# A change to a kernel

A Trainium2 kernel in raw Bass. Each change is traced through the code before it is run; then its result is given, and at the end why.

## The inputs

From the reference program:

~~~python
kernel_name = 'mk_prb_d1_jaxref_r8_cf0fcd'
_drawn_inputs = setup_inputs
def setup_inputs(seed: int=0):
    np.random.seed(seed)
    _w = jnp.asarray
    def _L0_attn_setup():
        import jax, jax.numpy as jnp
        import numpy as np
        N_HEAD = 16
        NEG_INF = jnp.finfo(jnp.float32).min
        key = jax.random.key(seed)
        k1, k2, k3, k4 = jax.random.split(key, 4)
        B, T, C = (4, 256, 128)
        x = jax.random.normal(k1, (B, T, C), dtype=jnp.float32)
        w_attn = jax.random.normal(k2, (C, 3 * C), dtype=jnp.float32) * C ** (-0.5)
        w_proj = jax.random.normal(k3, (C, C), dtype=jnp.float32) * C ** (-0.5)
        decay_raw = jax.random.normal(k4, (N_HEAD,), dtype=jnp.float32)
        return {'x': x, 'w_attn': w_attn, 'w_proj': w_proj, 'decay_raw': decay_raw}
    _L0_attn_in = _L0_attn_setup()
    def _L0_ffn_setup():
        import jax, jax.numpy as jnp
        import numpy as np
        B, T, D = (2, 256, 128)
        E, DFF, TOPK = (8, 512, 2)
        TEMPERATURE = 1.0
        key = jax.random.key(seed)
        k_x, k_w1, k_w2, k_r = jax.random.split(key, 4)
        x = jax.random.normal(k_x, (B, T, D), dtype=jnp.float32)
        W1 = jax.random.normal(k_w1, (E, DFF, D), dtype=jnp.float32) * 0.02
        W2 = jax.random.normal(k_w2, (E, D, DFF), dtype=jnp.float32) * 0.02
        Wr = jax.random.normal(k_r, (E, D), dtype=jnp.float32) * 0.02
        return {'x': x, 'W1': W1, 'W2': W2, 'Wr': Wr}
    _L0_ffn_in = _L0_ffn_setup()
    _d = {'L0_attn_x': _L0_attn_in['x'], 'L0_attn_w_attn': _L0_attn_in['w_attn'], 'L0_attn_w_proj': _L0_attn_in['w_proj'], 'L0_attn_decay_raw': _L0_attn_in['decay_raw'], 'L0_ffn_W1': _L0_ffn_in['W1'], 'L0_ffn_W2': _L0_ffn_in['W2'], 'L0_ffn_Wr': _L0_ffn_in['Wr']}
    _x0 = _d['L0_attn_x']
    _d['L0_attn_x'] = jax.random.normal(jax.random.fold_in(jax.random.key(seed), 1), (8, 512, 128), dtype=_x0.dtype)
    del _x0
    return _d
def setup_inputs(seed=0):
    import zlib
    import numpy as np
    out = dict(_drawn_inputs(seed))
    spreads = {}
    factors = {}
    for name, (base, spread) in spreads.items():
        noise = np.random.default_rng([zlib.crc32(name.encode()), seed]).standard_normal(out[name].shape)
        drawn = base * np.exp(spread * noise) if base else spread * noise
        out[name] = jnp.asarray(drawn.astype(out[name].dtype))
    for name, factor in factors.items():
        out[name] = (out[name] * factor).astype(out[name].dtype)
    return out
~~~

## The kernel

This version passes the check below. Parts that the changes do not touch are left out, as marked.

~~~python
from contextlib import ExitStack
import concourse.bass as bass
from concourse import mybir
F32 = mybir.dt.float32
F32R = mybir.dt.float32r
I32 = mybir.dt.int32
U32 = mybir.dt.uint32
BF16 = mybir.dt.bfloat16
ALU = mybir.AluOpType
ACT = mybir.ActivationFunctionType
AX = mybir.AxisListType
P = 128
BATCH, SEQ, C = 8, 512, 128
HEADS = 16
HD = C // HEADS
QUADS = 4
QROWS = P // QUADS
GROUPS = HEADS // QUADS
NGROUP = BATCH * GROUPS
TILES = SEQ // P
NTILE = BATCH * TILES
EXPERTS, DFF = 8, 512
FT = DFF // P
EPS = 1e-5
SCALE = float(HD) ** -0.5
NEG = -3.0e38
KINDS = 6
HEAD_ROWS = KINDS * HD
STRIP = 2 * QROWS
UNITS = 10
# ... lines 31 to 39 left out
         11: {0: ("R16",)},
         12: {0: ("R17",)}}
# ... lines 42 to 56 stand in the diff
RING = 8
ROWS_LAG = 2
ROW = C + 2
TOKEN_ROW = 1 + ROW
NOWHERE = 1 << 20
WIDE = C + EXPERTS
NORM_PARTS = (slice(0, TILES), slice(TILES, 4 * TILES), slice(4 * TILES, 6 * TILES), slice(6 * TILES, NTILE))
VCOL = HD + 1
PAIR = 2
VSTEP = PAIR * VCOL
# ... lines 67 to 69 left out
FILLS = 7
# ... lines 71 to 75 left out
def score_place(tile, quad):
    pair, strip = quad // 2, quad % 2
# ... lines 78 to 82 left out
    return tuple(u for u in range(UNITS) if u not in act_units(c))
def units_done(units, c, ready):
    return sum(len(units(k)) for k in range(c)) + sum(u < ready for u in units(c))
def probs_place(tile, quad):
    pair, strip = quad // 2, quad % 2
# ... lines 88 to 90 left out
def slot_steps(n):
    steps = []
# ... lines 93 to 95 left out
    def per_batch(kind, phase):
        if (n - phase) % GROUPS == 0:
            b = (n - phase) // GROUPS
            if 0 <= b < BATCH and b >= {"XT": 2, "V": 1, "RB": 2, "XN": 2}.get(kind, 0 if kind in ("YT", "PJ") else 1):
                steps.append((kind, b * GROUPS - n))
    def route(i):
        for kind in ROUTE.get(n, {}).get(i, ()):
            steps.append((kind, 0))
# ... lines 104 to 110 stand in the diff
    if n == EXPERT_SLOT:
        steps += [("WL", 0, 2), ("MI", 0), ("MU", 0, 0)]
        for s in range(SLOTS):
            steps.append(("MD", 0, s))
# ... lines 115 to 117 left out
    if n == EXPERT_SLOT - 1:
        steps += [("WL", 0, 0), ("WL", 0, 1)]
    per_batch("XT", -4)
    per_batch("RB", -4)
    if n != 1:
# ... lines 123 to 129 stand in the diff
    per_batch("YT", 6)
    if n > 1:
        step("SA", n, NGROUP, (0, 1))
# ... lines 133 to 138 stand in the diff
    per_batch("QR", -2)
    step("TE", n - 1, NGROUP, 2, 4)
    if n == 1:
        step("SA", n, NGROUP, (0, 1))
    per_batch("KM", -3)
# ... lines 144 to 164 left out
    first = TILES + ROW_TILES * (n - FIRST_ROWS_SLOT)
# ... lines 166 to 168 left out
    if 0 <= pick < TOPK:
        steps.append(("SC", 0, pick, sum(SENDS[:k]), sum(SENDS[:k + 1])))
    steps.extend(("PA", 0, b) for b in SUMS.get(n, ()))
    if (n - 2) % PAIR == PAIR - 1:
# ... lines 173 to 188 stand in the diff
    for kind, d, *_ in PROLOGUE:
        if kind in MISC_KINDS:
# ... lines 191 to 196 left out
MISC = misc_uses()
class At:
    def __init__(self, c):
        self.c = c
    def groups(self, per, more=0):
        return per * self.c + more
    def pairs(self, more=0):
        return self.c // PAIR + more
    def batches(self, per, more=0):
        return per * (self.c // GROUPS) + more
    def misc(self, kind, more=0):
        return MISC[kind, self.c] + more
    def misc_before(self, kind, groups, more=0):
# ... lines 210 to 213 left out
    def ring(self, size):
        return self.c % size
    @property
    def parity(self):
        return self.c // GROUPS % 2
def run_prologue(steps):
    for kind, d, *more in PROLOGUE:
        if kind in steps:
            steps[kind](At(d), *more)
# ... lines 223 to 227 left out
def build(nc, x_in, w_attn, w_proj, decay_raw, w1t, w2t, out):
    with ExitStack() as ctx:
        def sb(name, shape, dt=F32):
            return ctx.enter_context(nc.sbuf_tensor(name, shape, dt))
        def sem(name):
            return ctx.enter_context(nc.semaphore(name))
# ... lines 234 to 237 left out
        k_dram, q_dram = (nc.dram_tensor(name, (2, HEADS * HEAD_ROWS, SEQ), BF16).ap() for name in ("k_dram", "q_dram"))
        picked_dram = nc.dram_tensor("picked_dram", (BATCH * SEQ * TOPK, C), F32).ap()
        ps1 = ctx.enter_context(nc.psum_tensor("ps1", [P, 4, 512], F32))
# ... lines 241 to 245 left out
        w_qkv = sb("w_qkv", [P, 3 * C + EXPERTS])
        w_q = sb("w_q", [P, C])
        wo = sb("wo", [P, C])
        decay = sb("decay", [P, HEADS])
        decay_in = sb("decay_in", [P, HEADS])
        dec_neg = sb("dec_neg", [P, HEADS])
        dec_abs = sb("dec_abs", [P, HEADS])
        dec_exp = sb("dec_exp", [P, HEADS])
# ... lines 254 to 258 left out
        xn_all = sb("xn_all", [P, NTILE, TOKEN_ROW])
# ... lines 260 to 267 left out
        value_cols = values[:, :, :, 0:HEADS * VSTEP].rearrange("p a t (h d) -> p a t h d", d=VSTEP)[:, :, :, :, VCOL:]
# ... lines 269 to 274 left out
        k_parts, q_parts = (sb(name, [P, 3, SEQ], BF16) for name in ("k_parts", "q_parts"))
        k_rows, q_rows = (sb(name, [P, 4, 2, SEQ], BF16) for name in ("k_rows", "q_rows"))
        row_max = sb("row_max", [P, 2, TILES, QUADS])
        scores = sb("scores", [P, 2, UNITS, SEQ])
        probs = sb("probs", [P, 2, UNITS, SEQ])
        early_part = probs[:, 1].rearrange("p u k -> p (u k)")
        dist, log_dist = early_part[:, 0:SEQ], early_part[:, (UNITS - 1) * SEQ:]
# ... lines 282 to 286 left out
        ones, before = (sb(name, [P, P], BF16) for name in ("ones", "before"))
        logits = sb("logits", [P, NTILE * EXPERTS])
# ... lines 289 to 325 left out
        decay_loaded = sem("decay_loaded")
        xt_full = sem("xt_full")
        xt_copied = sem("xt_copied")
        vo_free = sem("vo_free")
# ... lines 330 to 336 stand in the diff
        w_loaded = sem("w_loaded")
        less_act = sem("less_act")
        pool_consts = sem("pool_consts")
        w_q_ready = sem("w_q_ready")
# ... lines 341 to 344 left out
        var_ready = sem("var_ready")
        rstd_ready = sem("rstd_ready")
# ... lines 347 to 349 left out
        centred_full = sem("centred_full")
        centred_copied = sem("centred_copied")
        vl_full = sem("vl_full")
        vm_free = sem("vm_free")
# ... lines 354 to 359 left out
        misc_free = sem("misc_free")
# ... lines 361 to 364 left out
        q_written = sem("q_written")
        k_loaded = [sem(f"k_loaded{g}") for g in range(GROUPS)]
        q_loaded = [sem(f"q_loaded{g}") for g in range(GROUPS)]
# ... lines 368 to 395 left out
        picked_loaded = [sem(f"picked_loaded{b}") for b in range(BATCH)]
        dve_summed = sem("dve_summed")
        pool_summed = sem("pool_summed")
        ident_ready = sem("ident_ready")
        row_masks_step = sem("row_masks_step")
        gap_ready = sem("gap_ready")
        dve_init = sem("dve_init")
        act_init = sem("act_init")
# ... lines 404 to 417 stand in the diff
            return v_back[:].rearrange("p t k -> p (t k)")[0:NTILE // 2, n * P:(n + 1) * P]
        def wait_v_stored(eng, last):
            eng.wait_ge(v_stored[0], 16 * 5)
# ... lines 421 to 426 stand in the diff
            return ps1[:, 2] if kind == "QA" and at.c == 0 else psM[:]
        half, w2_rows = EXPERTS * DFF // 2, w2t.rearrange("e (f p) c -> p (e f) c", p=P)
        w2_parts = (
            (w2[:, :half].rearrange("p (f c) -> p f c", c=C), w2_rows[:, :EXPERTS * FT // 2]),
            (w2[:, half:].rearrange("p (f c) -> p f c", c=C), w2_rows[:, EXPERTS * FT // 2:]))
        def add_picked(engine, eng, batches, summed):
            def step(at, b):
# ... lines 434 to 437 left out
                if b < BATCH // 2:
                    eng.wait_ge(misc_free, MISC["PJ", b * GROUPS] + 1)
# ... lines 440 to 447 left out
        def part_rows(dst, at, some):
            return dst[at.parity].rearrange("(r k) s -> r k s", k=KINDS)[some]
        def head_rows(at, first):
# ... lines 451 to 456 stand in the diff
                def x_rows(b):
                    return x_in[b].rearrange("(t p) c -> p t c", p=P)
                sp.dma_start(x_all[:, 0:TILES, :], x_rows(0)).then_inc(first_x_loaded, 16)
                sp.dma_start(decay_in[:], decay_raw.rearrange("(a h) -> a h", a=1).broadcast_to([P, HEADS])
                             ).then_inc(decay_loaded, 16)
                sp.dma_start(w_qkv[:], w_attn).then_inc(w_loaded, 16)
                for n, (first, end) in enumerate(((1, 4), (4, BATCH))):
                    sp.dma_start(x_all[:, first * TILES:end * TILES, :],
                                 x_in[first:end].rearrange("b (t p) c -> p (b t) c", p=P)).then_inc(x_loaded[n], 16)
                sp.dma_start(wo[:], w_proj).then_inc(consts_dma, 16)
                def fill_step(at, n):
                    if n == 0:
                        sp.wait_ge(slot_table, 2)
                    first, end = n * SLOTS // FILLS, (n + 1) * SLOTS // FILLS
# ... lines 471 to 477 left out
                def values_store(at):
                    b = at.c // GROUPS
                    wait_staged(sp, b)
                    sp.dma_start(v_dram[b - 1], v_stage(b).rearrange("p t k -> p (t k)")
                                 ).then_inc(v_stored[max(0, b - 5)], 16)
# ... lines 483 to 486 left out
                def scales_load(at):
# ... lines 488 to 491 left out
                    if b >= 3:
                        sp.wait_ge(misc_full, at.misc_before("PJ", 3 * GROUPS, 1))
# ... lines 494 to 505 left out
                def keys_write(at, part=1):
                    sp.wait_ge(misc_free, at.misc("KA", 1))
                    some = head_rows(at, part)
                    rows = part_rows(k_dram, at, some)
                    for first, n in ((0, 3), (3, 2), (5, 1)):
# ... lines 511 to 528 stand in the diff
                    if at.c == 0:
# ... lines 530 to 542 stand in the diff
                    sp.dma_start(xt[:, at.parity, :],
                                 xt_dram[bass.ds(at.batches(1, -2), 1)].rearrange("b p s -> p (b s)")
                                 ).then_inc(xt_loaded, 16)
                before_slots = {"KW": keys_write, "QW": queries_write, "KD": keys_load, "QD": queries_load,
                                "XS": xt_store, "VS": values_store, "RO": rstd_store, "RB": scales_load}
# ... lines 548 to 554 left out
                def expert_loads(at, part):
                    if part == 0:
                        sp.wait_ge(rows_sent, 16 * TOPK * NTILE)
                        for dst, src in w2_parts:
                            sp.dma_start(dst, src).then_inc(w2_dma, 16)
# ... lines 560 to 564 left out
                    sp.wait_ge(p1_free, (EXPERT_SLOT - 2 + part) * UNITS)
# ... lines 566 to 582 left out
                for b in (0, 1, 4, 5, 6, 2, 3, 7):
                    if b in DVE_BATCHES:
                        sp.wait_ge(dve_summed, TOPK * (DVE_BATCHES.index(b) + 1))
                        sp.wait_ge(misc_free, MISC["PJ", b * GROUPS] + 1)
                    else:
                        sp.wait_ge(pool_summed, TOPK * (POOL_BATCHES.index(b) + 1))
                    sp.dma_start(out[b].rearrange("(t p) c -> p t c", p=P),
                                 x_all[:, b * TILES:(b + 1) * TILES, :]).then_inc(out_stored, 16)
                sp.wait_ge(out_stored, 16 * BATCH)
                sp.wait_ge(xt_loaded, 16 * (BATCH - 2))
            @block.gpsimd
            def _(pool):
# ... lines 595 to 602 left out
                nc.gpsimd.affine_select(out=ident[:], in_=ident[:], compare_op=ALU.is_equal, fill=0.0, base=0,
                                        pattern=[[-1, P]], channel_multiplier=1).then_inc(ident_ready, 1)
                pool.wait_ge(ident_ready, 1)
                nc.gpsimd.tensor_scalar(centre, ident[:], 1.0, -1.0 / C, ALU.mult, ALU.add).then_inc(centre_ready, 1)
                nc.gpsimd.iota(dist[:], pattern=[[-1, SEQ]], base=SEQ - P, channel_multiplier=1,
                               allow_small_or_imprecise_dtypes=True).then_inc(ident_ready, 1)
                nc.gpsimd.iota(rank[:], pattern=[[-1, EXPERTS]], base=EXPERTS, channel_multiplier=0,
                               allow_small_or_imprecise_dtypes=True).then_inc(ident_ready, 1)
                nc.gpsimd.affine_select(out=before[:], in_=ones[:], compare_op=ALU.is_ge, fill=0.0, base=-1,
                                        pattern=[[1, P]], channel_multiplier=-1).then_inc(ident_ready, 1)
# ... lines 613 to 617 left out
                def rstd_step(at):
                    n = at.c
                    tiles = NORM_PARTS[n]
                    pool.wait_ge(var_ready, 3 * n + 3)
# ... lines 622 to 627 stand in the diff
                def logits_step(at):
# ... lines 629 to 638 stand in the diff
                def causal_step(at):
                    g = at.c
                    pool.wait_ge(wdist_ready, (g + 1) * QUADS)
                    w = wdist[:, g * QUADS:(g + 1) * QUADS, SEQ - P:]
# ... lines 643 to 646 left out
                def less_step(at, i):
                    r = at.ring(2)
                    for strip in range(2):
# ... lines 650 to 652 left out
                        pool.wait_ge(p1_free, at.groups(UNITS, u + 1))
                        for k, (col, tile) in enumerate(P1_TILES[i]):
                            quad = 2 * (k if i == 2 else i // 3) + strip
                            part = scores[:, r, u, col:col + (tile + 1) * P]
# ... lines 657 to 659 left out
                def send_step(at, pick, first, end):
                    if first == 0:
# ... lines 662 to 664 left out
                        pool.wait_ge(rows_normal, NTILE - TILES)
                    for t in range(first, end):
                        nc.gpsimd.indirect_dma_start(
                            out=rows_dram, out_offset=bass.IndirectOffsetOnAxis(ap=xn_all[:, t, 0:1].bitcast(U32), axis=0),
                            in_=xn_all[:, t, 1:], in_offset=None).then_inc(rows_sent, 16)
# ... lines 670 to 681 left out
            def _(act):
                act.wait_ge(dve_init, 2)
                nc.scalar.activation(dec_exp[:], dec_abs[:], ACT.Exp, scale=-1.0).then_inc(act_init, 1)
                act.wait_ge(act_init, 1)
                nc.scalar.activation(dec_log[:], dec_exp[:], ACT.Ln, bias=1.0).then_inc(act_init, 1)
                act.wait_ge(dve_init, 3)
                nc.scalar.activation(log_dist, dist, ACT.Ln, bias=1.0).then_inc(act_init, 1)
# ... lines 689 to 695 left out
                def xt_copy(at):
                    b = at.c // GROUPS
                    act.wait_ge(xt_full, b + 1)
                    nc.scalar.activation(xt_start(b), xt_bank(b), ACT.Copy).then_inc(xt_copied, 1)
# ... lines 700 to 711 stand in the diff
                def gap_step(at):
                    act.wait_ge(gates_step, GAP_STEP)
                    nc.scalar.activation(gap_exp, gap_exp, ACT.Exp).then_inc(gap_ready, 1)
                def counts_copy(at):
                    act.wait_ge(misc_full, at.misc("CT", 1))
                    nc.scalar.activation(counts[:].rearrange("p t e -> p (t e)"), psM[:, 0:(NTILE + 1) * EXPERTS], ACT.Copy
                                         ).then_inc(misc_free, 1)
                def less_act_step(at, units):
                    r = at.ring(2)
                    for u in units:
                        act.wait_ge(p1_free, at.groups(UNITS, u + 1))
                        part, pair = scores[:, r, u, :], u // (UNITS // 2)
                        quad = 2 * pair + u % 2
                        nc.scalar.activation(part, part, ACT.Identity, scale=-1.0,
                                             bias=row_max[:, r, TILES - 1, quad:quad + 1]).then_inc(less_act, 1)
                def hi_step(kind, parts, written, first_written):
                    def step(at):
                        act.wait_ge(misc_full, at.misc(kind, 1))
# ... lines 730 to 733 left out
                        nc.scalar.activation(parts[:, 0], parts_bank(kind, at), ACT.Copy).then_inc(hi_ready, 1)
                    return step
                def mid_step(kind, number, parts):
                    def step(at):
                        act.wait_ge(rest_ready, at.batches(2, number))
                        nc.scalar.activation(parts[:, 1], parts_bank(kind, at), ACT.Copy).then_inc(mid_ready, 1)
                    return step
                def v_step(at):
                    act.wait_ge(v_loaded, at.batches(16))
                    act.wait_ge(rstd_ready, 4)
                    act.wait_ge(pv_full, at.groups(1, -GROUPS))
                    for t in range(TILES):
                        tile = at.batches(TILES, t)
                        last = nc.scalar.activation(value_cols[:, at.parity, t, :, 0:HD],
                                                    v_back[:, t, 0:C].rearrange("p (h d) -> p h d", d=HD),
                                                    ACT.Copy, scale=rstd[:, tile:tile + 1])
                    last.then_inc(values_ready, 1)
# ... lines 751 to 763 stand in the diff
                        nc.scalar.activation(probs[:, at.ring(2), w, :], psT[:, w % 2], ACT.Exp, scale=-1.0
                                             ).then_inc(exp_ready, 1)
                def hidden_step(at, s):
                    s += 1
                    act.wait_ge(up_full, s + 1)
                    if s >= 2:
                        act.wait_ge(down_full, s - 1)
# ... lines 771 to 777 stand in the diff
                run_slots(parts)
# ... lines 779 to 792 stand in the diff
                    dve.wait_ge(stats_ready, n + 1)
                    even, odd = stats[:, tiles, 0:3], stats[:, tiles, 3:6]
# ... lines 795 to 797 left out
                    v.tensor_tensor(var, even[:, :, 2], odd[:, :, 2], ALU.add).then_inc(var_ready, 1)
                    dve.wait_ge(var_ready, 3 * n + 1)
                    v.tensor_scalar(m, m, 0.5, None, ALU.mult)
                    v.tensor_tensor(gap, gap, gap, ALU.mult)
                    v.tensor_scalar(var, var, 1.0 / C, EPS, ALU.mult, ALU.add).then_inc(var_ready, 1)
                    dve.wait_ge(var_ready, 3 * n + 2)
                    v.scalar_tensor_tensor(out=var, in0=gap, scalar=0.25, in1=var, op0=ALU.mult, op1=ALU.add
                                           ).then_inc(var_ready, 1)
                def norm_stats(at, n, first, end):
                    if first == NORM_PARTS[n].start:
                        dve.wait_ge((first_x_loaded, *x_loaded, x_loaded[1])[n], 16)
                    for t in range(first, end):
                        last = v.bn_stats(stats[:, t, :], x_all[:, t, :])
# ... lines 811 to 824 stand in the diff
                        last = v.tensor_scalar(xn_all[:, t, 3:], x_all[:, t, :], mean[:, t:t + 1],
                                               rstd[:, t:t + 1], ALU.subtract, ALU.mult)
                    last.then_inc(xn_ready, 1)
                def rest_step(kind, number, parts):
                    def step(at):
                        dve.wait_ge(hi_ready, at.batches(2, number))
                        bank = parts_bank(kind, at)
                        nc.vector.tensor_tensor(bank, bank, parts[:, 0], ALU.subtract).then_inc(rest_ready, 1)
                    return step
                def lo_step(kind, number, parts):
                    def step(at):
                        dve.wait_ge(mid_ready, at.batches(2, number))
                        nc.vector.tensor_tensor(parts[:, 2], parts_bank(kind, at), parts[:, 1], ALU.subtract
                                                ).then_inc(misc_free, 1)
                    return step
# ... lines 840 to 851 stand in the diff
                    if b == 1:
                        dve.wait_ge(xt_copied, 2)
                        dve.wait_ge(vl_full, 2)
                    else:
                        dve.wait_ge(xt_loaded, 16 * (b - 1))
# ... lines 857 to 864 stand in the diff
                    instruction.then_inc(gates_step, 1)
                    dve.wait_ge(gates_step, done[0])
                lg = logits[:].rearrange("p (t e) -> p t e", e=EXPERTS)
                def wide(t):
                    return t.rearrange("p (t a) -> p t a", a=1).broadcast_to([P, NTILE, EXPERTS])
                ranks = rank[:].rearrange("p (a e) -> p a e", a=1).broadcast_to([P, NTILE, EXPERTS])
                def best_of(src, top, pick):
                    step(v.tensor_reduce(top, src, AX.X, ALU.max))
                    step(v.tensor_tensor(pick[:], src, wide(top), ALU.is_equal))
                def best_rank(pick):
                    step(v.tensor_tensor(pick[:], pick[:], ranks, ALU.mult))
                    step(v.tensor_reduce(best, pick[:], AX.X, ALU.max))
# ... lines 877 to 883 stand in the diff
                    best_rank(pick1)
                def route_pick1(at):
                    first_best(pick1)
                    step(v.scalar_tensor_tensor(out=masked[:], in0=pick1[:], scalar=NEG, in1=lg,
                                                op0=ALU.mult, op1=ALU.add))
# ... lines 889 to 907 left out
                def route_slots(at):
                    dve.wait_ge(misc_free, MISC["CT", 4] + 1)
# ... lines 910 to 947 left out
                def p1_step(at, i):
                    r = at.ring(2)
                    if i == 0:
                        if at.c < GROUPS:
                            dve.wait_ge(wdist_causal, at.c + 1)
                        if at.c >= 2:
                            dve.wait_ge(turned, at.groups(UNITS, -UNITS))
# ... lines 955 to 958 left out
                    for strip in range(2):
                        u = 2 * i + strip
                        dve.wait_ge(p1_full, at.groups(UNITS, u + 1))
# ... lines 962 to 972 left out
                    set_rows(1, gate2)
                def turn_outputs(at):
# ... lines 975 to 981 stand in the diff
                    dve.wait_ge(den_ready, at.pairs(1))
                    g0 = at.g // PAIR * PAIR
                    v.tensor_tensor(scaled_y[:, :, g0:g0 + PAIR, :], pair_o[:, :, :, 0:HD],
                                    rden[:].rearrange("p j (e a) -> p j e a", a=1).broadcast_to([P, SEQ // QROWS, PAIR, HD]),
                                    ALU.mult).then_inc(y_scaled, 1)
                def turn_back(at):
                    dve.wait_ge(y_scaled, at.batches(GROUPS // PAIR, GROUPS // PAIR))
                    v.transpose(yt[:], y_q[:, 0:SEQ]).then_inc(y_turned, 1)
                def pj_step(at):
                    dve.wait_ge(misc_full, at.misc("PJ", 1))
                    dve.wait_ge(rows_normal, at.batches(TILES))
                    x = x_all[:, bass.ds(at.batches(TILES), TILES), :]
                    nc.vector.tensor_tensor(x, psM[:].rearrange("p (t c) -> p t c", t=TILES), x,
                                            ALU.add).then_inc(misc_free, 1)
                def token_copy(s):
                    dve.wait_ge(slot_xt_full, s + 1)
                    v.tensor_copy(slot_xt[:, s % 2], ps1[:, 2 + s % 2, 0:P]).then_inc(slot_xt_ready, 1)
# ... lines 999 to 1004 left out
                def slot_out(at, s):
                    dve.wait_ge(down_full, s + 1)
                    v.tensor_scalar(slot_y[s % RING], psT[:, s % 2, 0:C], slot_rows[s % RING][:, 1:2], None,
                                    ALU.mult).then_inc(y_ready, 1)
# ... lines 1009 to 1017 left out
            def _(pe):
                pe.wait_ge(ident_ready, 4)
                mm = nc.tensor.matmul
                def misc_use(at, kind):
                    if MISC[kind, at.c]:
                        pe.wait_ge(misc_free, at.misc(kind))
# ... lines 1024 to 1026 left out
                def xt_turn(at):
# ... lines 1028 to 1030 left out
                    else:
                        pe.wait_ge(x_loaded[b // TILES], 16)
# ... lines 1033 to 1038 left out
                def centre_weights(at):
                    pe.wait_ge(centre_ready, 1)
                    pe.wait_ge(w_loaded, 16)
                    mm(ps1[:, 0, 0:3 * C + EXPERTS], centre, w_qkv[:], start=True, stop=True).then_inc(centred_full, 1)
# ... lines 1043 to 1063 stand in the diff
                                  w_qkv[:, 2 * C:], start=True, stop=True)
                    last.then_inc(vl_full, 1)
# ... lines 1066 to 1075 left out
                def all_heads_step(kind, w):
                    def step(at):
# ... lines 1078 to 1083 left out
                        if kind == "KA" and at.c == GROUPS:
                            pe.wait_ge(vm_free, BATCH)
                        if at.c == 0:
                            pe.wait_ge(w_q_ready, 2)
                        mm(parts_bank(kind, at), w, xt[:, at.parity, :], start=True, stop=True).then_inc(misc_full, 1)
                    return step
                def p1_step(at, i):
                    if i == 0:
                        pe.wait_ge(q_loaded[at.g], at.batches(32, 32))
# ... lines 1093 to 1102 stand in the diff
                    if at.c == EXPERT_SLOT and i < 2:
                        pe.wait_ge(slot_xt_ready if i else hidden_ready, SLOTS)
                    for k, (col, tile) in enumerate(P1_TILES[i]):
# ... lines 1106 to 1115 left out
                def turn_step(at, w0, w1):
                    for w in range(w0, w1):
# ... lines 1118 to 1122 left out
                        if at.c == 0 and w == 0:
                            pe.wait_ge(xt_copied, BATCH)
                        if at.c == EXPERT_SLOT - 1 and w == 0:
                            pe.wait_ge(y_ready, SLOTS)
                        if at.c * UNITS + w >= 2:
                            pe.wait_ge(exp_ready, at.groups(UNITS, w - 1))
# ... lines 1129 to 1140 left out
                def pv_step(at, chunk):
                    if chunk == 0 and at.c == 0:
                        pe.wait_ge(vo_free, BATCH)
                        pe.wait_ge(rstd_copied, 2)
                    second = at.g % PAIR == 1
# ... lines 1146 to 1154 stand in the diff
                    for quad in range(QUADS):
                        (unit, a), n = probs_place(tile, quad), SEQ - tile * P
                        first = (at.g * QUADS + quad) * VSTEP + (0 if second else VCOL)
# ... lines 1158 to 1186 left out
                def first_slots(at):
                    pe.wait_ge(slot_table, 6)
                    pe.wait_ge(p1_free, EXPERT_SLOT * UNITS)
# ... lines 1190 to 1234 left out
~~~

## The check

Each version is built for the chip and then run in the instruction-level simulator with its race detector on. The run must end, and the outputs must be finite and agree with the reference within bounds. A version can fail by a data race, a semaphore race, a deadlock, NaN or inf, wrong values, a read of memory that it has not written, or a refusal by the build. The simulator fills memory that was never written with NaN and refuses most reads of bytes that still belong to an earlier tile.

## Change 1, to the kernel above

~~~diff
--- before.py
+++ after.py
@@ -42,15 +42,17 @@
 FIRST_SEND_SLOT = 8
 ALL_UNITS = UNITS * NGROUP
 TOPK = 2
-EARLY = {0: {0: (("LN", 10), ("LN", 11)),
-             1: (("VL", 28),) + tuple(("LN", h) for h in range(12, 16)),
-             2: (("CZ", 1),) + tuple(("LC", b * GROUPS) for b in range(6)),
-             3: (("XN", 4),),
-             4: (("V0", 0), ("RS", 3), ("LC", 24), ("LC", 28), ("CZ", 2)) + tuple(
-                 (kind, b * GROUPS) for kind, b in (("VS", 6), ("VS", 7), ("XS", 2), ("XS", 3), ("XS", 4), ("XS", 5), ("XS", 6),
-                                                    ("XS", 7)))},
-         1: {2: (("RT", 1),), 3: (("RO", 1),), 4: (("CZ", 3),)}}
-FIRST_ROWS_SLOT, ROW_TILES = 1, 4
+EARLY = {0: {1: (("RT", 0), ("XB", 24), ("VL", 16), ("LN", 7), ("RO", 0), ("RB", 4), ("VS", 4), ("VS", 8), ("VS", 12),
+                 ("KD", 1), ("QD", 1)),
+             2: (("XB", 28), ("VL", 20), ("LN", 8), ("LN", 9), ("CZ", 1)),
+             3: (("VL", 24), ("LN", 10), ("LN", 11)),
+             4: (("VL", 28),) + tuple(("LN", h) for h in range(12, 16)) + (("TL", 0), ("XN", 4)) + tuple(
+                 ("LC", b * GROUPS) for b in range(1, 4)) + (("BN", 0, 2, 16, 24), ("RS", 2), ("BN", 0, 3, 24, 32)) + tuple(
+                 (kind, b * GROUPS) for kind, b in (("VS", 4), ("VS", 5), ("VS", 6), ("VS", 7), ("XS", 2), ("XS", 3), ("XS", 4),
+                                                    ("XS", 5), ("XS", 6), ("XS", 7)))},
+         1: {1: (("RS", 3), ("CZ", 2)), 2: (("RT", 1),), 3: (("RO", 1),),
+             4: tuple(("LC", b * GROUPS) for b in range(4, BATCH)) + (("CZ", 3),)}}
+FIRST_ROWS_SLOT, ROW_TILES = 2, 5
 SENDS = (3, 3, 3, 4, 3, 3, 3, 4, 3, 3)
 SECOND_PICK_SLOT = FIRST_SEND_SLOT + len(SENDS)
 SLOTS = (BATCH * SEQ * TOPK + EXPERTS * (P - 1)) // P
@@ -104,7 +106,7 @@
     def p1(i):
         step("P1", n, NGROUP, i)
         route(i)
-        steps.extend((kind, c - n) for kind, c in EARLY.get(n, {}).get(i, ()))
+        steps.extend((kind, c - n, *more) for kind, c, *more in EARLY.get(n, {}).get(i, ()))
     if n > 0:
         step("KD", n + 1, NGROUP)
         step("QD", n + 1, NGROUP)
@@ -123,7 +125,8 @@
         p1(0)
         p1(1)
     step("TE", n - 1, NGROUP, 0, 2)
-    per_batch("KA", -3)
+    if n != 1:
+        per_batch("KA", -3)
     per_batch("QA", -2)
     per_batch("VR", -2)
     per_batch("V", -1)
@@ -133,6 +136,7 @@
     if n == 1:
         p1(0)
         p1(1)
+        per_batch("KA", -3)
     step("PV", n - 2, NGROUP, 0)
     step("PV", n - 2, NGROUP, 1)
     per_batch("KR", -3)
@@ -173,16 +177,11 @@
         step("OT", n - 2, NGROUP)
     return steps
 PROLOGUE = [
-    ("BN", 0, 0, 0, 4), ("RS", 0), ("WU", 10), ("WC", 0), ("WU", 6), ("LN", 0), ("LN", 1), ("NX", 0), ("XB", 0), ("XB", 4),
-    ("LN", 2), ("KA", 0), ("QA", 0), ("BN", 0, 1, 4, 16), ("RS", 1),
-    ("KR", 0), ("QR", 0), ("KM", 0), ("QM", 0), ("KL", 0), ("QL", 0), ("XB", 8), ("VL", 0), ("LN", 3), ("CZ", 0),
-    ("KW", 0, 0), ("QW", 0, 0), ("KD", 0), ("QD", 0),
-    ("XB", 12), ("VL", 4), ("RT", 0), ("LN", 4), ("LN", 5), ("BN", 0, 2, 16, 20),
-    ("XB", 16), ("VL", 8), ("LN", 6), ("LN", 7), ("BN", 0, 2, 20, 24), ("RS", 2),
-    ("XB", 20), ("VL", 12), ("BN", 0, 3, 24, 28),
-    ("XB", 24), ("VL", 16), ("BN", 0, 3, 28, 32),
-    ("XB", 28), ("VL", 20), ("LN", 8), ("LN", 9), ("VL", 24),
-    ("RO", 0), ("KW", 0, 1), ("QW", 0, 1), ("RB", 4), ("VS", 4), ("VS", 8), ("VS", 12), ("VS", 16), ("KD", 1), ("QD", 1), ("VS", 20)]
+    ("BN", 0, 0, 0, 4), ("RS", 0), ("WU", 5), ("WC", 0), ("WU", 8), ("NX", 0), ("XB", 0), ("LN", 0), ("KA", 0), ("QA", 0),
+    ("XB", 4), ("KR", 0), ("QR", 0), ("KM", 0), ("QM", 0), ("KL", 0), ("QL", 0), ("BN", 0, 1, 4, 8), ("LN", 1), ("LN", 2),
+    ("KW", 0, 0), ("QF", 0), ("XB", 8), ("VL", 0), ("BN", 0, 1, 8, 12), ("LN", 3), ("CZ", 0), ("XB", 12), ("VL", 4),
+    ("KD", 0), ("QG", 0), ("BN", 0, 1, 12, 16), ("RS", 1), ("LN", 4), ("XB", 16), ("VL", 8), ("LN", 5),
+    ("XB", 20), ("VL", 12), ("LN", 6), ("KW", 0, 1), ("QW", 0, 1)]
 MISC_KINDS = ("KA", "QA", "PJ", "CT")
 def misc_uses():
     uses = {}
@@ -330,7 +329,6 @@
         v_stored = [sem(f"v_stored{k}") for k in range(3)]
         v_loaded = sem("v_loaded")
         values_ready = sem("values_ready")
-        first_v_ready = sem("first_v_ready")
         k_first = sem("k_first")
         q_first = sem("q_first")
         logits_ready = sem("logits_ready")
@@ -404,14 +402,15 @@
         def xt_start(b):
             return xt[:, b, :] if b < 2 else xt_early[:, b - 2, :]
         def v_stage(b):
-            flat = (probs[:, 0].rearrange("p u k -> p (u k)")[:, b * TILES * WIDE:(b + 1) * TILES * WIDE] if b < 6 else
+            first = 2 * TILES * TOKEN_ROW + (b - 1) * TILES * WIDE
+            flat = (xn_all[:].rearrange("p t k -> p (t k)")[:, first:first + TILES * WIDE] if b < 6 else
                     o_q[:] if b == 6 else y_q[:])
             return flat.rearrange("p (t k) -> p t k", k=WIDE)
         def wait_staged(eng, b):
             eng.wait_ge(vo_free, b + 1)
             eng.wait_ge(vm_free, b + 1)
         def vl_banks(b):
-            if b > 5:
+            if b > 3:
                 return psO, psM
             return (ps1[:, 0], ps1[:, 1]) if b % 2 == 0 else (psO, ps1[:, 3])
         def rstd_stage(n):
@@ -421,6 +420,10 @@
             if last:
                 eng.wait_ge(v_stored[1], 16)
                 eng.wait_ge(v_stored[2], 16)
+        def first_half(half, first, end):
+            return vl_banks(0)[half][:, 0:2 * WIDE].rearrange("p (t k) -> p t k", k=WIDE)[:, :, first:end]
+        def first_logits(half):
+            return logits[:].rearrange("p (t e) -> p t e", e=EXPERTS)[:, 2 * half:2 * half + 2, :]
         def xt_bank(b):
             return psM[:] if b == 0 else psT[:, b % 2]
         def parts_bank(kind, at):
@@ -451,6 +454,19 @@
             if at.c > 0:
                 return slice(0, P)
             return slice(0, QROWS) if first == 0 else slice(QROWS, P)
+        def write_queries(queue, at, part):
+            queue.wait_ge(misc_free, at.misc("QA", 1))
+            some = head_rows(at, part)
+            rows = part_rows(q_dram, at, some)
+            for part_no, (first, n) in enumerate(((0, 3), (3, 2), (5, 1))):
+                queue.dma_start(rows[:, first:first + n],
+                                q_parts[some, part_no:part_no + 1].broadcast_to([some.stop - some.start, n, SEQ])
+                                ).then_inc(q_written if part else q_first, 16)
+        def rows_load(queue, dst, src, at, loaded):
+            heads = src[at.parity].rearrange("(g a b r) s -> g b r a s", g=GROUPS, a=2, b=2)
+            for strip in range(2):
+                queue.dma_start(dst[strip * STRIP:strip * STRIP + HEAD_ROWS, at.ring(4)], heads[at.g, strip]
+                                ).then_inc(loaded[at.g], 16)
         with nc.Block() as block:
             @block.sync
             def _(sp):
@@ -511,18 +527,7 @@
                         sp.dma_start(rows[:, first:first + n], k_parts[some, 0:n]
                                      ).then_inc(k_written if part else k_first, 16)
                 def queries_write(at, part=1):
-                    sp.wait_ge(misc_free, at.misc("QA", 1))
-                    some = head_rows(at, part)
-                    rows = part_rows(q_dram, at, some)
-                    for part_no, (first, n) in enumerate(((0, 3), (3, 2), (5, 1))):
-                        sp.dma_start(rows[:, first:first + n],
-                                     q_parts[some, part_no:part_no + 1].broadcast_to([some.stop - some.start, n, SEQ])
-                                     ).then_inc(q_written if part else q_first, 16)
-                def rows_load(dst, src, at, loaded):
-                    heads = src[at.parity].rearrange("(g a b r) s -> g b r a s", g=GROUPS, a=2, b=2)
-                    for strip in range(2):
-                        sp.dma_start(dst[strip * STRIP:strip * STRIP + HEAD_ROWS, at.ring(4)], heads[at.g, strip]
-                                     ).then_inc(loaded[at.g], 16)
+                    write_queries(sp, at, part)
                 def keys_load(at):
                     if at.c >= 4:
                         sp.wait_ge(p1_full, at.groups(UNITS, -3 * UNITS))
@@ -530,13 +535,11 @@
                         sp.wait_ge(k_first, 48)
                     elif at.g == 0 or at.c == 1:
                         sp.wait_ge(k_written, at.batches(48, 48))
-                    rows_load(k_rows, k_dram, at, k_loaded)
+                    rows_load(sp, k_rows, k_dram, at, k_loaded)
                 def queries_load(at):
-                    if at.c == 0:
-                        sp.wait_ge(q_first, 48)
-                    elif at.g == 0 or at.c == 1:
+                    if at.g == 0 or at.c == 1:
                         sp.wait_ge(q_written, at.batches(48, 48))
-                    rows_load(q_rows, q_dram, at, q_loaded)
+                    rows_load(sp, q_rows, q_dram, at, q_loaded)
                 def xt_step(at):
                     sp.wait_ge(xt_stored, 16 * (BATCH - 2))
                     sp.wait_ge(misc_free, at.misc_before("QA", GROUPS, 1))
@@ -622,6 +625,8 @@
                     nc.gpsimd.tensor_tensor(rstd[:, tiles], var_eps[:, tiles], minus_half[:, tiles], ALU.pow
                                             ).then_inc(rstd_ready, 1)
                 def rows_step(at, first, end):
+                    if first == TILES:
+                        pool.wait_ge(v_stored[0], 16 * 5)
                     for t in range(first, end):
                         nc.gpsimd.tensor_scalar(xn_all[:, t, 3:], x_all[:, t, :], mean[:, t:t + 1], rstd[:, t:t + 1],
                                                 ALU.subtract, ALU.mult).then_inc(rows_normal, 1)
@@ -629,10 +634,7 @@
                     b = at.c // GROUPS
                     wait_staged(pool, b)
                     dst = logits[:].rearrange("p (t e) -> p t e", e=EXPERTS)[:, b * TILES:(b + 1) * TILES, :]
-                    if b == 0:
-                        nc.gpsimd.tensor_copy(dst, v_stage(b)[:, :, C:]).then_inc(logits_ready, 1)
-                        return
-                    pool.wait_ge(rstd_ready, 3 if b < 6 else 4)
+                    pool.wait_ge(rstd_ready, 2 if b < 4 else 3 if b < 6 else 4)
                     scale = rstd[:, b * TILES:(b + 1) * TILES].rearrange("p (t a) -> p t a", a=1)
                     nc.gpsimd.tensor_tensor(dst, v_stage(b)[:, :, C:], scale.broadcast_to([P, TILES, EXPERTS]), ALU.mult
                                             ).then_inc(logits_ready, 1)
@@ -700,12 +702,22 @@
                 def wide_copy(at):
                     b = at.c // GROUPS
                     act.wait_ge(vl_full, b + 1)
+                    if b == 0:
+                        act.wait_ge(dve_init, 1)
+                        nc.scalar.activation(value_cols[:, 0, 0:2, :, 0:HD], first_half(0, 0, C).rearrange(
+                            "p t (h d) -> p t h d", d=HD), ACT.Copy)
+                        nc.scalar.activation(first_logits(0), first_half(0, C, WIDE), ACT.Copy).then_inc(vo_free, 1)
+                        return
                     nc.scalar.activation(v_stage(b)[:, 0:2, :],
                                          vl_banks(b)[0][:, 0:2 * WIDE].rearrange("p (t k) -> p t k", k=WIDE), ACT.Copy
                                          ).then_inc(vo_free, 1)
-                def centred_copy(at):
-                    act.wait_ge(centred_full, 1)
-                    nc.scalar.activation(w_qkv[:], ps1[:, 0, 0:3 * C + EXPERTS], ACT.Copy).then_inc(centred_copied, 1)
+                def queries_first(at):
+                    write_queries(act, at, 0)
+                def queries_start(at):
+                    act.wait_ge(q_first, 48)
+                    rows_load(act, q_rows, q_dram, at, q_loaded)
+                def load_exp(at):
+                    nc.scalar.activation(dec_exp[:], dec_abs[:], ACT.Exp, scale=-1.0)
                 def rstd_copy(at):
                     act.wait_ge(rstd_turned, at.c + 1)
                     nc.scalar.activation(rstd_stage(at.c), psO[0:NTILE // 2, SEQ - P:], ACT.Copy).then_inc(rstd_copied, 1)
@@ -751,13 +763,11 @@
                 def exp_step(at, w0, w1):
                     if w0 == 0 and at.c >= 2:
                         act.wait_ge(pv_full, at.groups(1, -1))
-                    if w0 == 0 and at.c == 0:
-                        wait_v_stored(act, False)
-                        act.wait_ge(logits_ready, 6)
-                        act.wait_ge(first_v_ready, 1)
                     if w0 == 0 and at.c == 1:
                         act.wait_ge(xt_stored, 16 * (BATCH - 2))
                     for w in range(w0, w1):
+                        if at.c == 1 and w == UNITS - 2:
+                            act.wait_ge(var_ready, 3 * len(NORM_PARTS))
                         if at.c == 1 and w == UNITS - 1:
                             act.wait_ge(wdist_ready, HEADS)
                         act.wait_ge(turned, at.groups(UNITS, w + 1))
@@ -771,7 +781,7 @@
                     nc.scalar.activation(hidden_t[:, s % 2], ps1[:, s % 2], ACT.Silu).then_inc(hidden_ready, 1)
                 parts = {"KA": hi_step("KA", k_parts, k_written, k_first), "KM": mid_step("KA", 1, k_parts),
                          "QA": hi_step("QA", q_parts, q_written, q_first), "QM": mid_step("QA", 2, q_parts),
-                         "V": v_step, "TE": exp_step, "WC": centred_copy, "RT": rstd_copy,
+                         "V": v_step, "TE": exp_step, "QF": queries_first, "QG": queries_start, "TL": load_exp, "RT": rstd_copy,
                          "XB": xt_copy, "VL": wide_copy, "LN": ln_step, "GX": gap_step, "CT": counts_copy,
                          "SA": less_act_step, "MI": lambda at: hidden_step(at, -1), "MU": hidden_step}
                 run_prologue(parts)
@@ -779,14 +789,6 @@
             @block.vector
             def _(dve):
                 nc.vector.memset(values[:], 0.0).then_inc(dve_init, 1)
-                dve.wait_ge(decay_loaded, 16)
-                nc.vector.tensor_scalar(dec_neg[:], decay_in[:], -1.0, None, ALU.mult).then_inc(row_masks_step, 1)
-                dve.wait_ge(row_masks_step, 1)
-                nc.vector.tensor_tensor(dec_abs[:], decay_in[:], dec_neg[:], ALU.max).then_inc(dve_init, 1)
-                dve.wait_ge(ident_ready, 3)
-                nc.vector.tensor_scalar(dist, dist, 0.0, None, ALU.max).then_inc(dve_init, 1)
-                dve.wait_ge(dve_init, 1)
-                nc.vector.memset(value_cols[:, :, :, :, HD:], 1.0).then_inc(w_q_ready, 1)
                 v = nc.vector
                 def norm_sums(n):
                     tiles = NORM_PARTS[n]
@@ -811,14 +813,25 @@
                     if end < NORM_PARTS[n].stop:
                         return
                     last.then_inc(stats_ready, 1)
+                    if n == 0:
+                        dve.wait_ge(decay_loaded, 16)
+                        v.tensor_scalar(dec_neg[:], decay_in[:], -1.0, None, ALU.mult).then_inc(row_masks_step, 1)
+                        dve.wait_ge(row_masks_step, 1)
+                        v.tensor_tensor(dec_abs[:], decay_in[:], dec_neg[:], ALU.max).then_inc(dve_init, 1)
                     norm_sums(n)
                     if n == 0:
+                        dve.wait_ge(ident_ready, 3)
+                        v.tensor_scalar(dist, dist, 0.0, None, ALU.max).then_inc(dve_init, 1)
+                        scaled_weights()
+                        dve.wait_ge(dve_init, 1)
+                        v.memset(value_cols[:, :, :, :, HD:], 1.0).then_inc(w_q_ready, 1)
                         dve.wait_ge(act_init, 2)
                         v.scalar_tensor_tensor(out=decay[:], in0=decay_in[:], scalar=0.0, in1=dec_log[:],
                                                op0=ALU.max, op1=ALU.add).then_inc(decay_ready, 1)
-                def scaled_weights(at):
-                    dve.wait_ge(centred_copied, 1)
-                    v.tensor_scalar(w_q[:], w_qkv[:, 0:C], SCALE, None, ALU.mult).then_inc(w_q_ready, 1)
+                def scaled_weights():
+                    dve.wait_ge(centred_full, 1)
+                    v.tensor_scalar(w_q[:], ps1[:, 0, 0:C], SCALE, None, ALU.mult).then_inc(w_q_ready, 1)
+                    v.tensor_copy(w_qkv[:, C:], ps1[:, 0, C:3 * C + EXPERTS]).then_inc(centred_copied, 1)
                 def normalise(at):
                     dve.wait_ge(rstd_ready, 1)
                     for t in range(TILES):
@@ -840,12 +853,13 @@
                 def wide_copy(at):
                     b = at.c // GROUPS
                     dve.wait_ge(vl_full, b + 1)
+                    if b == 0:
+                        v.tensor_copy(value_cols[:, 0, 2:4, :, 0:HD], first_half(1, 0, C).rearrange(
+                            "p t (h d) -> p t h d", d=HD))
+                        v.tensor_copy(first_logits(1), first_half(1, C, WIDE)).then_inc(vm_free, 1)
+                        return
                     v.tensor_copy(v_stage(b)[:, 2:4, :],
                                   vl_banks(b)[1][:, 0:2 * WIDE].rearrange("p (t k) -> p t k", k=WIDE)).then_inc(vm_free, 1)
-                def first_values(at):
-                    wait_staged(dve, 0)
-                    v.tensor_copy(value_cols[:, 0, :, :, 0:HD],
-                                  v_stage(0)[:, :, 0:C].rearrange("p t (h d) -> p t h d", d=HD)).then_inc(first_v_ready, 1)
                 def scale_tokens(at):
                     b = at.c // GROUPS
                     dve.wait_ge(scales_loaded, 16 * b)
@@ -857,8 +871,9 @@
                     v.tensor_tensor(xt[:, at.parity, :], xt[:, at.parity, :], yt[:], ALU.mult).then_inc(xt_scaled, 1)
                 number_parts = {"VL": wide_copy,
                                 "KR": rest_step("KA", 1, k_parts), "KL": lo_step("KA", 1, k_parts),
-                                "QR": rest_step("QA", 2, q_parts), "QL": lo_step("QA", 2, q_parts), "XN": scale_tokens, "V0": first_values}
-                run_prologue({**number_parts, "BN": norm_stats, "WC": scaled_weights, "NX": normalise})
+                                "QR": rest_step("QA", 2, q_parts), "QL": lo_step("QA", 2, q_parts), "XN": scale_tokens}
+                number_parts["BN"] = norm_stats
+                run_prologue({**number_parts, "BN": norm_stats, "NX": normalise})
                 done = [0]
                 def step(instruction):
                     done[0] += 1
@@ -877,7 +892,9 @@
                 def first_best(pick):
                     step(v.tensor_tensor(pick[:], pick[:], wide(best), ALU.is_equal))
                 def route_best1(at):
-                    dve.wait_ge(logits_ready, BATCH)
+                    dve.wait_ge(logits_ready, BATCH - 1)
+                    dve.wait_ge(vo_free, 1)
+                    dve.wait_ge(vm_free, 1)
                     dve.wait_ge(ident_ready, 4)
                     best_of(lg, top1, pick1)
                 def route_rank1(at):
@@ -975,7 +992,7 @@
                     dve.wait_ge(pv_full, at.groups(1, 1))
                     if at.pairs() == 0:
                         wait_v_stored(dve, True)
-                        dve.wait_ge(logits_ready, BATCH)
+                        dve.wait_ge(logits_ready, BATCH - 1)
                     v.transpose(o_q[:, 0:SEQ], psO[:]).then_inc(o_ready, 1)
                     dve.wait_ge(o_ready, at.pairs(1))
                     v.reciprocal(rden[:], pair_o[:, :, :, HD]).then_inc(den_ready, 1)
@@ -1043,21 +1060,20 @@
                 def rstd_turn(at):
                     n = at.c
                     pe.wait_ge(rstd_ready, 4 if n else 2)
-                    pe.wait_ge(vo_free, BATCH if n else 2)
+                    pe.wait_ge(vo_free, BATCH if n else 4)
                     nc.tensor.transpose(psO[0:NTILE // 2, SEQ - P:], rstd[:, n * NTILE // 2:(n + 1) * NTILE // 2], ident[:]
                                         ).then_inc(rstd_turned, 1)
                 def wide_step(at):
                     b = at.c // GROUPS
                     pe.wait_ge(xt_copied, b + 1)
                     if b >= 2:
-                        pe.wait_ge(vo_free, b if b > 5 else b - 1)
-                        pe.wait_ge(vm_free, b - 1 if b < 7 else b)
+                        pe.wait_ge(vo_free, b - 1 if b < 4 else b)
+                        pe.wait_ge(vm_free, b - 1 if b < 5 else b)
                     if b == 0:
                         pe.wait_ge(centred_copied, 1)
-                    if b == 3:
+                    if b == 4:
                         pe.wait_ge(rstd_copied, 1)
-                    if b == 6:
-                        pe.wait_ge(misc_free, 1)
+                        pe.wait_ge(misc_free, MISC["KA", 0] + 1)
                     for t in range(TILES):
                         bank = vl_banks(b)[t // 2]
                         last = mm(bank[:, t % 2 * WIDE:(t % 2 + 1) * WIDE], xt_start(b)[:, t * P:(t + 1) * P],
@@ -1093,10 +1109,10 @@
                         pe.wait_ge(k_loaded[at.g], at.batches(32, 32))
                     step = at.c * UNITS // 2 + i
                     if step == 0:
-                        pe.wait_ge(vo_free, 5)
-                        pe.wait_ge(vm_free, 5)
+                        pe.wait_ge(vo_free, 3)
+                        pe.wait_ge(vm_free, 3)
                     if step == 1:
-                        pe.wait_ge(vm_free, 6)
+                        pe.wait_ge(vm_free, 4)
                         pe.wait_ge(misc_free, MISC["QA", 0] + 1)
                     if step >= 2:
                         pe.wait_ge(p1_free, 2 * step - 2)
@@ -1146,9 +1162,7 @@
                     if chunk == 0 and at.c > 0 and not second:
                         pe.wait_ge(o_ready, at.pairs())
                     if chunk == 0 and at.g == 0:
-                        if at.c == 0:
-                            pe.wait_ge(first_v_ready, 1)
-                        else:
+                        if at.c > 0:
                             pe.wait_ge(values_ready, at.batches(1))
                     tile = (0, 1, 3, 2)[chunk]
                     pe.wait_ge(exp_ready, at.groups(UNITS, {0: 7, 1: 9, 3: 9, 2: 10}[tile]))
~~~

### Trace

1. The diff, in order.
- EARLY, FIRST_ROWS_SLOT and ROW_TILES: prologue steps move into slot 0, and some steps of slot 0 into slot 1; row normalisation starts at slot 2, five tiles per slot.
- p1: EARLY entries may carry extra arguments. KA moves behind p1(1) in slot 1.
- PROLOGUE: reordered, with QF and QG new and BN part 1 cut in three.
- `first_v_ready` goes.
- v_stage for b 1..5 moves from probs[:, 0] to xn_all. vl_banks gives psO/psM for b > 3.
- Batch 0 is copied straight into value_cols and logits. LC is dropped for b = 0.
- First query DMAs move to the ACT queue. TL is a dummy Exp.
- exp_step loses three waits and gains one on var_ready.
- DVE start-up is reordered; scaled_weights reads PSUM and writes w_q and w_qkv.
- Waits in rstd_turn, wide_step, p1_step, pv_step, route_best1 and turn_outputs change.

2. Coverage of moved steps. BN part 1 is 4-8, 8-12, 12-16, which is NORM_PARTS[1]; part 2 is 16-24; part 3 is 24-32. VS 4, 8, 12 are c values for b = 1, 2, 3; the comprehension adds b = 4..7. Each store occurs once. `v_stored[max(0, b - 5)]` gives entry 0 five stores, 80, matching the waits. LC runs for b = 1..3 and 4..7: seven increments, matching `BATCH - 1`. LN covers 0..15, and XB and VL each cover b = 0..7.

3. Does the new stage fit xn_all and avoid its rows? TOKEN_ROW = 131, WIDE = 136. The start is 2*4*131 = 1048. b = 1 takes 1048..1592, b = 3 takes 2136..2680, b = 5 takes 3224..3768; the tensor has 4192. `normalise` writes tiles 0..3, below 524. rows_step first writes tile 4, in slot 2, behind `pool.wait_ge(v_stored[0], 16 * 5)`; the logits reads of b 4 and 5 sit earlier on Pool, in slot 1, and Pool learns that they are complete through DVE: route_best1 waits logits_ready 7, and less_step on Pool waits for p1_free counts that DVE raises after that, ahead of rows_step. set_rows on DVE writes columns 0..2 of each row later: turn_outputs of the first pair waits for all v_stored, and the CT count is tied to c = 4. Whether some initial write to xn_all's leading columns exists is in lines left out.

4. Rows: slots 2..7 at five tiles reach tile 34, so a cap at 32 is needed in the omitted lines; the last slot before FIRST_SEND_SLOT 8 is enough for 28 tiles. pj_step for b waits 4*b rows; b = 1 needs tiles 4..7, done by slot 2.

5. PSUM banks of the wide product. b = 0 and 2 use ps1 banks 0, 1; b = 1 and 3 use psO and ps1 bank 3; b = 4..7 use psO and psM. b = 2 waits 1 and 1, after b = 0. b = 3 waits 2 and 2, after b = 1. b = 4 waits vo_free 4, vm_free 3, rstd_copied 1 and misc_free 1, so psO, its rstd columns and KA's psM are free. b = 5 waits 5 and 5; b = 7 waits 7 and 7. P1 step 0 takes banks 0, 1 with counts 3 and 3 (b = 2 done). Step 1 takes banks 2, 3 with vm_free 4 (b = 3 done) and QA released. No two engines meet in a bank.

6. rstd_turn(0) waits vo_free 4, and ACT's VL 12 is in the prologue, so no cycle. It precedes VL 16 on PE. RT 1 in slot 1 waits rstd_ready 4; Pool's RS 3 is at i = 1 and needs var_ready 12, produced by DVE in slot 0. SA of group 1 follows on Pool, so it does not block RS 3.

7. Start-up cycle? DVE does BN 0, dec_abs (dve_init 2), norm_sums, dist (3), then waits centred_full. PE reaches WC after ident_ready 4, centre_ready and w_loaded, none shown to need DVE. ACT's Exp and Ln need dve_init 2 and supply act_init 2. That chain has no loop. ACT then runs XB 0, LN 0, KA 0, QA 0, XB 4; PE runs XB 0, KA 0, QA 0, XB 4, which agree. A hidden wait in all_heads_step on a second xt_copied would jam; those lines are left out.

8. Is w_qkv ready for KA 0? DVE increments w_q_ready at w_q, then copies w_qkv, then memsets the ones column with the second increment. PE waits for 2. The copy lies between them on one queue, and VectorE is strict FIFO according to the Trainium skill (TensorE page, queue depths). norm_sums relies on the same form, reading `gap` after only a later increment. The wide product waits centred_copied directly, which also frees ps1 bank 0 before VL 0.

9. Batch 0 values. ACT waits dve_init 1 before writing tiles 0, 1, columns 0:HD; DVE writes tiles 2, 3. The ones column is disjoint. Source and destination are both [P, 2, 16, 8]; PSUM reads are legal on both engines. The old path did not scale b = 0 either, since its tokens were normalised. Does PV lose an order with first_v_ready? For tiles 0, 1 it has vo_free 8; for tiles 2, 3 PE has passed vm_free 7 in wide_step and vm_free 8 in KA of slot 1. route_best1 waits vo_free 1 and vm_free 1 for the logits.

10. Removed waits in exp_step guarded probs[:, 0], which held the old stage; nothing shown stages there now. For c = 1, unit 8 gets a var_ready 12 wait. xt_stored and LN waits stay.

11. Queries on ACT. QF waits misc_free 2 and writes heads 0..3, 32*6 = 192 rows, three DMAs into q_first = 48. QG waits 48 and loads 192 rows, q_loaded[0] = 32. Can SP's load for c = 4 fill that count? It needs q_written 96, from QA 4, which PE issues after P1 of group 0 has waited for 32. The order holds. SP's QD 1 waits q_written 48 from QW 0 1. All completion waits ask full multiples of 16, as the DMA page of the Trainium skill demands.

12. Scale path: RT 0, RO 0, RB 4, then XN 4 in slot 0 i = 4, before KA 4 in slot 1. Batch 1 uses tiles 4..7, inside rstd_ready 2. LC for b < 4 waits 2, b < 6 waits 3 with RS 2 in slot 0, b 6, 7 wait 4. TL rewrites dec_exp, whose only shown reader is an earlier ACT instruction.

13. Weighing: no fault follows from the printed lines. The riskiest new access is staging in xn_all, closed by Pool's v_stored wait of 80 and, for the logits reads, by route_best1's wait for logits_ready and the later p1_free counts that Pool waits for. Remaining doubt rests in omitted lines: aliases of xn_all, slot handlers for XB on PE, and KA's xt wait. The forecast is a pass.

Verdict before the run: it passes the check (chance of passing: 77 in 100).

### Result

The version passed the check. It also gave the right result on a Trainium2 chip.

## Why change 1 passed

A near version deadlocked:

~~~text
DeadlockException: Deadlock detected!
simulate(): machine quiescent with 27 timeline(s) still parked — deadlock:
  core 0 I-123: parked on SemWait { wait: SyncWait { sync_type: semaphore, id: 134, ant_name: Some("rstd_copied"), wait_mode: sem_ge_imm, wait_value: Some(2), wait_reg: None }, receive_overhead_ns: 0 }
  core 0 I-1551: parked on SemWait { wait: SyncWait { sync_type: semaphore, id: 125, ant_name: Some("rstd_ready"), wait_mode: sem_ge_imm, wait_value: Some(3), wait_reg: None }, receive_overhead_ns: 35 }
[cut]
~~~

From that version to this one:

~~~diff
--- before.py
+++ after.py
@@ -635,5 +635,5 @@
                     wait_staged(pool, b)
                     dst = logits[:].rearrange("p (t e) -> p t e", e=EXPERTS)[:, b * TILES:(b + 1) * TILES, :]
-                    pool.wait_ge(rstd_ready, 3 if b < 6 else 4)
+                    pool.wait_ge(rstd_ready, 2 if b < 4 else 3 if b < 6 else 4)
                     scale = rstd[:, b * TILES:(b + 1) * TILES].rearrange("p (t a) -> p t a", a=1)
                     nc.gpsimd.tensor_tensor(dst, v_stage(b)[:, :, C:], scale.broadcast_to([P, TILES, EXPERTS]), ALU.mult
~~~

The place that could most easily have broken is the order on Pool in slot 0, `i = 4`. `EARLY` now queues LC for b = 1, 2, 3, then `("BN", 0, 2, 16, 24), ("RS", 2)`. Before the change RS 2 stood in `PROLOGUE`, ahead of every LC, so the old `pool.wait_ge(rstd_ready, 3 if b < 6 else 4)` could be met.

RS 0, RS 1 and RS 2 are Pool steps that raise `rstd_ready` to 1, 2 and 3. The near version kept the threshold of 3 for b = 1, so Pool parked in front of the instruction that supplies the third increment. The message shows I-1551 parked on `rstd_ready` >= 3, likely that LC. I-123, parked on `rstd_copied` >= 2, is likely the RO 1 step on SP, whose lines are left out; PE cannot have reached `pv_step` of slot 2, since it meets `rstd_turn(1)` in slot 1 first. The second copy needs `rstd_turn(1)`, which waits for `rstd_ready` 4, and RS 3 sits still later on Pool.

The line `2 if b < 4 else 3 if b < 6 else 4` breaks the cycle. It stays safe for the data, since b = 1..3 read `rstd` tiles 4..15, which is `NORM_PARTS[1]`, written by RS 1. LC for b = 4..7 runs in slot 1 at `i = 4`, after RS 2 and RS 3. The deciding rule comes from the code: a wait cannot precede its only supplier on one in-order queue.

The trace in hindsight. The forecast was right, but step 12 only half reached the deciding point. It gives the thresholds, "LC for b < 4 waits 2", and matches 3 with "RS 2 in slot 0". It does not say that RS 2 comes after LC 4, 8 and 12 on Pool, so that a threshold of 3 would hang. Step 13 names the `xn_all` staging as the riskiest access instead.
Step 6 is false in one detail: it puts SA on Pool, but `"SA": less_act_step` makes it an ACT step that takes a tuple of units. Its conclusion that SA does not block RS 3 still holds. 
Steps 3, 4 and 7 left doubts on omitted lines: an initial write to `xn_all`, the cap at 32 tiles, and the wait in `all_heads_step`. The simulator pass shows that none of them fails the check, and the chip gave the right result.

To carry over. When producer steps move later in a static per-engine schedule, list that engine's new order and compare each semaphore threshold with the increments queued before it. Then check that a lowered threshold still covers the data read.
